# Semaphore set and helper functions of the fused four-stage kernel: attention-stage scores, linear-attention stage, and GELU stage on the scalar engine

A Trainium2 kernel in raw Bass, reviewed for correctness before it was run.

## The reference

~~~python
import numpy as np
import jax
import jax.numpy as jnp
def _softmax(x, axis=-1):
    return jax.nn.softmax(x, axis=axis)
def _gelu(x):
    return jax.nn.gelu(x, approximate=True)
def _silu(x):
    return jax.nn.silu(x)
def _sigmoid(x):
    return jax.nn.sigmoid(x)
def _layernorm(x, axis=-1, eps=1e-05):
    m = jnp.mean(x, axis=axis, keepdims=True)
    v = jnp.var(x, axis=axis, keepdims=True)
    return (x - m) / jnp.sqrt(v + eps)
def _scatter_add(tgt, idx, src, axis=0):
    return tgt.at[idx].add(src)
def _segment_sum(src, seg, n):
    return jax.ops.segment_sum(src, seg, n)
kernel_name = 'mk_seq_postln_d2_jaxref_r8_f47c53'
def setup_inputs(seed: int=0):
    np.random.seed(seed)
    _w = jnp.asarray
    def _L0_attn_setup():
        import jax, jax.numpy as jnp
        import numpy as np
        D_MODEL = 128
        N_HEADS = 16
        LOCAL_W = 128
        GLOBAL_W = 128
        LN_EPS = 1e-05
        def _mha(x, W_in, b_in, W_out, b_out, mask):
            B, T, D = x.shape
            hd = D // N_HEADS
            qkv = x @ W_in.T + b_in
            q, k, v = jnp.split(qkv, 3, axis=-1)
            def heads(t):
                return t.reshape(B, T, N_HEADS, hd).transpose(0, 2, 1, 3)
            q, k, v = (heads(q), heads(k), heads(v))
            scale = 1.0 / jnp.sqrt(jnp.asarray(hd, x.dtype))
            scores = jnp.einsum('bhqd,bhkd->bhqk', q, k) * scale + mask
            a = jax.nn.softmax(scores, axis=-1)
            o = jnp.einsum('bhqk,bhkd->bhqd', a, v).transpose(0, 2, 1, 3).reshape(B, T, D)
            return o @ W_out.T + b_out
        def _sliding_window_attn(q, W_in, b_in, W_out, b_out, window):
            B, S, D = q.shape
            nw = (S + window - 1) // window
            pad = nw * window - S
            if pad > 0:
                q = jnp.pad(q, ((0, 0), (0, pad), (0, 0)))
            qw = q.reshape(B * nw, window, D)
            mask = jnp.triu(jnp.ones((window, window), dtype=q.dtype), k=1)
            out = _mha(qw, W_in, b_in, W_out, b_out, mask)
            return out.reshape(B, nw * window, D)[:, :S, :]
        key = jax.random.key(seed)
        ks = jax.random.split(key, 12)
        D = D_MODEL
        s = 1.0 / np.sqrt(D)
        pl, _ = jnp.linalg.qr(jax.random.normal(ks[0], (D, D), jnp.float32))
        pg, _ = jnp.linalg.qr(jax.random.normal(ks[1], (D, D), jnp.float32))
        return {'x': jax.random.normal(ks[2], (2, 512, D), jnp.float32), 'proj_local': pl, 'proj_global': pg, 'Wl_in': jax.random.uniform(ks[3], (3 * D, D), jnp.float32, -s, s), 'bl_in': jnp.zeros((3 * D,), jnp.float32), 'Wl_out': jax.random.uniform(ks[4], (D, D), jnp.float32, -s, s), 'bl_out': jnp.zeros((D,), jnp.float32), 'Wg_in': jax.random.uniform(ks[5], (3 * D, D), jnp.float32, -s, s), 'bg_in': jnp.zeros((3 * D,), jnp.float32), 'Wg_out': jax.random.uniform(ks[6], (D, D), jnp.float32, -s, s), 'bg_out': jnp.zeros((D,), jnp.float32), 'fusion_w': jnp.ones((2,), jnp.float32), 'ln_gamma': jnp.ones((D,), jnp.float32), 'ln_beta': jnp.zeros((D,), jnp.float32)}
    _L0_attn_in = _L0_attn_setup()
    def _L0_ffn_setup():
        import jax, jax.numpy as jnp
        import numpy as np
        DIM = 128
        def _reference_tuple_inner(x, W_r, W_k, W_v, mu_r, mu_k):
            B, T, C = x.shape
            x_prev = jnp.concatenate([jnp.zeros((B, 1, C), x.dtype), x[:, :-1, :]], axis=1)
            xr = mu_r * x + (1.0 - mu_r) * x_prev
            xk = mu_k * x + (1.0 - mu_k) * x_prev
            r = jax.nn.sigmoid(jnp.einsum('btc,dc->btd', xr, W_r))
            k = jnp.einsum('btc,dc->btd', xk, W_k)
            k_act = jnp.square(jax.nn.relu(k))
            out = r * jnp.einsum('btc,dc->btd', k_act, W_v)
            new_state = x[:, -1, :]
            return (out, new_state)
        key = jax.random.key(seed)
        ks = jax.random.split(key, 6)
        B, T, C = (8, 256, DIM)
        x = jax.random.normal(ks[0], (B, T, C), dtype=jnp.float32)
        s = 1.0 / np.sqrt(C)
        W_r = jax.random.uniform(ks[1], (C, C), jnp.float32, -s, s)
        W_k = jax.random.uniform(ks[2], (C, C), jnp.float32, -s, s)
        W_v = jax.random.uniform(ks[3], (C, C), jnp.float32, -s, s)
        mu_r = jax.random.uniform(ks[4], (C,), jnp.float32)
        mu_k = jax.random.uniform(ks[5], (C,), jnp.float32)
        return {'x': x, 'W_r': W_r, 'W_k': W_k, 'W_v': W_v, 'mu_r': mu_r, 'mu_k': mu_k}
    _L0_ffn_in = _L0_ffn_setup()
    def _L1_attn_setup():
        import jax, jax.numpy as jnp
        import numpy as np
        EPS = 1e-06
        NUM_HEADS = 16
        def _phi(x):
            return jax.nn.elu(x) + 1.0
        key = jax.random.key(seed)
        ks = jax.random.split(key, 5)
        B, S, D = (2, 256, 128)
        scale = 1.0 / np.sqrt(D)
        return {'x': jax.random.normal(ks[0], (B, S, D), dtype=jnp.float32), 'Wq': jax.random.normal(ks[1], (D, D), dtype=jnp.float32) * scale, 'bq': jnp.zeros((D,), dtype=jnp.float32), 'Wk': jax.random.normal(ks[2], (D, D), dtype=jnp.float32) * scale, 'bk': jnp.zeros((D,), dtype=jnp.float32), 'Wv': jax.random.normal(ks[3], (D, D), dtype=jnp.float32) * scale, 'bv': jnp.zeros((D,), dtype=jnp.float32), 'Wo': jax.random.normal(ks[4], (D, D), dtype=jnp.float32) * scale, 'bo': jnp.zeros((D,), dtype=jnp.float32)}
    _L1_attn_in = _L1_attn_setup()
    def _L1_ffn_setup():
        import jax, jax.numpy as jnp
        import numpy as np
        D_IN, D_HID = (128, 512)
        def _ternary(key, shape):
            return jax.random.randint(key, shape, -1, 2).astype(jnp.float32)
        def _tlin(x, w, s):
            return jnp.einsum('bsi,oi->bso', x, w) * s
        key = jax.random.key(seed)
        ks = jax.random.split(key, 12)
        inv = lambda fan: 1.0 / np.sqrt(fan).astype(np.float32)
        return {'x': jax.random.normal(ks[0], (4, 256, D_IN), dtype=jnp.float32), 'w1_w': _ternary(ks[1], (D_HID, D_IN)), 'w1_s': jax.random.uniform(ks[2], (D_HID,), dtype=jnp.float32) * inv(D_IN), 'w2_w': _ternary(ks[3], (D_HID, D_IN)), 'w2_s': jax.random.uniform(ks[4], (D_HID,), dtype=jnp.float32) * inv(D_IN), 'h1_w': _ternary(ks[5], (D_HID, D_HID)), 'h1_s': jax.random.uniform(ks[6], (D_HID,), dtype=jnp.float32) * inv(D_HID), 'h2_w': _ternary(ks[7], (D_HID, D_HID)), 'h2_s': jax.random.uniform(ks[8], (D_HID,), dtype=jnp.float32) * inv(D_HID), 'w3_w': _ternary(ks[9], (D_IN, D_HID)), 'w3_s': jax.random.uniform(ks[10], (D_IN,), dtype=jnp.float32) * inv(D_HID)}
    _L1_ffn_in = _L1_ffn_setup()
    _d = {'L0_attn_x': _L0_attn_in['x'], 'L0_attn_proj_local': _L0_attn_in['proj_local'], 'L0_attn_proj_global': _L0_attn_in['proj_global'], 'L0_attn_Wl_in': _L0_attn_in['Wl_in'], 'L0_attn_bl_in': _L0_attn_in['bl_in'], 'L0_attn_Wl_out': _L0_attn_in['Wl_out'], 'L0_attn_bl_out': _L0_attn_in['bl_out'], 'L0_attn_Wg_in': _L0_attn_in['Wg_in'], 'L0_attn_bg_in': _L0_attn_in['bg_in'], 'L0_attn_Wg_out': _L0_attn_in['Wg_out'], 'L0_attn_bg_out': _L0_attn_in['bg_out'], 'L0_attn_fusion_w': _L0_attn_in['fusion_w'], 'L0_attn_ln_gamma': _L0_attn_in['ln_gamma'], 'L0_attn_ln_beta': _L0_attn_in['ln_beta'], 'L0_ffn_W_r': _L0_ffn_in['W_r'], 'L0_ffn_W_k': _L0_ffn_in['W_k'], 'L0_ffn_W_v': _L0_ffn_in['W_v'], 'L0_ffn_mu_r': _L0_ffn_in['mu_r'], 'L0_ffn_mu_k': _L0_ffn_in['mu_k'], 'L1_attn_Wq': _L1_attn_in['Wq'], 'L1_attn_bq': _L1_attn_in['bq'], 'L1_attn_Wk': _L1_attn_in['Wk'], 'L1_attn_bk': _L1_attn_in['bk'], 'L1_attn_Wv': _L1_attn_in['Wv'], 'L1_attn_bv': _L1_attn_in['bv'], 'L1_attn_Wo': _L1_attn_in['Wo'], 'L1_attn_bo': _L1_attn_in['bo'], 'L1_ffn_w1_w': _L1_ffn_in['w1_w'], 'L1_ffn_w1_s': _L1_ffn_in['w1_s'], 'L1_ffn_w2_w': _L1_ffn_in['w2_w'], 'L1_ffn_w2_s': _L1_ffn_in['w2_s'], 'L1_ffn_h1_w': _L1_ffn_in['h1_w'], 'L1_ffn_h1_s': _L1_ffn_in['h1_s'], 'L1_ffn_h2_w': _L1_ffn_in['h2_w'], 'L1_ffn_h2_s': _L1_ffn_in['h2_s'], 'L1_ffn_w3_w': _L1_ffn_in['w3_w'], 'L1_ffn_w3_s': _L1_ffn_in['w3_s']}
    _x0 = _d['L0_attn_x']
    _d['L0_attn_x'] = jax.random.normal(jax.random.fold_in(jax.random.key(seed), 1), (8, 1024, 128), dtype=_x0.dtype)
    del _x0
    return _d
def reference(L0_attn_x, L0_attn_proj_local, L0_attn_proj_global, L0_attn_Wl_in, L0_attn_bl_in, L0_attn_Wl_out, L0_attn_bl_out, L0_attn_Wg_in, L0_attn_bg_in, L0_attn_Wg_out, L0_attn_bg_out, L0_attn_fusion_w, L0_attn_ln_gamma, L0_attn_ln_beta, L0_ffn_W_r, L0_ffn_W_k, L0_ffn_W_v, L0_ffn_mu_r, L0_ffn_mu_k, L1_attn_Wq, L1_attn_bq, L1_attn_Wk, L1_attn_bk, L1_attn_Wv, L1_attn_bv, L1_attn_Wo, L1_attn_bo, L1_ffn_w1_w, L1_ffn_w1_s, L1_ffn_w2_w, L1_ffn_w2_s, L1_ffn_h1_w, L1_ffn_h1_s, L1_ffn_h2_w, L1_ffn_h2_s, L1_ffn_w3_w, L1_ffn_w3_s):
    def _L0_attn_ref(x, proj_local, proj_global, Wl_in, bl_in, Wl_out, bl_out, Wg_in, bg_in, Wg_out, bg_out, fusion_w, ln_gamma, ln_beta):
        import jax, jax.numpy as jnp
        import numpy as np
        D_MODEL = 128
        N_HEADS = 16
        LOCAL_W = 128
        GLOBAL_W = 128
        LN_EPS = 1e-05
        def _mha(x, W_in, b_in, W_out, b_out, mask):
            B, T, D = x.shape
            hd = D // N_HEADS
            qkv = x @ W_in.T + b_in
            q, k, v = jnp.split(qkv, 3, axis=-1)
            def heads(t):
                return t.reshape(B, T, N_HEADS, hd).transpose(0, 2, 1, 3)
            q, k, v = (heads(q), heads(k), heads(v))
            scale = 1.0 / jnp.sqrt(jnp.asarray(hd, x.dtype))
            scores = jnp.einsum('bhqd,bhkd->bhqk', q, k) * scale + mask
            a = jax.nn.softmax(scores, axis=-1)
            o = jnp.einsum('bhqk,bhkd->bhqd', a, v).transpose(0, 2, 1, 3).reshape(B, T, D)
            return o @ W_out.T + b_out
        def _sliding_window_attn(q, W_in, b_in, W_out, b_out, window):
            B, S, D = q.shape
            nw = (S + window - 1) // window
            pad = nw * window - S
            if pad > 0:
                q = jnp.pad(q, ((0, 0), (0, pad), (0, 0)))
            qw = q.reshape(B * nw, window, D)
            mask = jnp.triu(jnp.ones((window, window), dtype=q.dtype), k=1)
            out = _mha(qw, W_in, b_in, W_out, b_out, mask)
            return out.reshape(B, nw * window, D)[:, :S, :]
        lqs = x @ proj_local
        gqs = x @ proj_global
        local_out = _sliding_window_attn(lqs, Wl_in, bl_in, Wl_out, bl_out, LOCAL_W)
        global_out = _sliding_window_attn(gqs, Wg_in, bg_in, Wg_out, bg_out, GLOBAL_W)
        w = jax.nn.softmax(fusion_w, axis=0)
        fused = w[0] * local_out + w[1] * global_out
        mu = jnp.mean(fused, axis=-1, keepdims=True)
        var = jnp.mean(jnp.square(fused - mu), axis=-1, keepdims=True)
        return (fused - mu) * jax.lax.rsqrt(var + LN_EPS) * ln_gamma + ln_beta
    def _L0_ffn_ref(x, W_r, W_k, W_v, mu_r, mu_k):
        import jax, jax.numpy as jnp
        import numpy as np
        DIM = 128
        def _reference_tuple_inner(x, W_r, W_k, W_v, mu_r, mu_k):
            B, T, C = x.shape
            x_prev = jnp.concatenate([jnp.zeros((B, 1, C), x.dtype), x[:, :-1, :]], axis=1)
            xr = mu_r * x + (1.0 - mu_r) * x_prev
            xk = mu_k * x + (1.0 - mu_k) * x_prev
            r = jax.nn.sigmoid(jnp.einsum('btc,dc->btd', xr, W_r))
            k = jnp.einsum('btc,dc->btd', xk, W_k)
            k_act = jnp.square(jax.nn.relu(k))
            out = r * jnp.einsum('btc,dc->btd', k_act, W_v)
            new_state = x[:, -1, :]
            return (out, new_state)
        return _reference_tuple_inner(x, W_r, W_k, W_v, mu_r, mu_k)[0]
    def _L1_attn_ref(x, Wq, bq, Wk, bk, Wv, bv, Wo, bo):
        import jax, jax.numpy as jnp
        import numpy as np
        EPS = 1e-06
        NUM_HEADS = 16
        def _phi(x):
            return jax.nn.elu(x) + 1.0
        B, S, D = x.shape
        H = NUM_HEADS
        hd = D // H
        q = (x @ Wq.T + bq).reshape(B, S, H, hd).transpose(0, 2, 1, 3)
        k = (x @ Wk.T + bk).reshape(B, S, H, hd).transpose(0, 2, 1, 3)
        v = (x @ Wv.T + bv).reshape(B, S, H, hd).transpose(0, 2, 1, 3)
        q = _phi(q)
        k = _phi(k)
        kv_cum = jnp.cumsum(k[..., :, None] * v[..., None, :], axis=2)
        k_cum = jnp.cumsum(k, axis=2)
        num = jnp.einsum('bhsd,bhsde->bhse', q, kv_cum)
        den = jnp.einsum('bhsd,bhsd->bhs', q, k_cum)
        out = num / (den[..., None] + EPS)
        out = out.transpose(0, 2, 1, 3).reshape(B, S, D)
        return out @ Wo.T + bo
    def _L1_ffn_ref(x, w1_w, w1_s, w2_w, w2_s, h1_w, h1_s, h2_w, h2_s, w3_w, w3_s):
        import jax, jax.numpy as jnp
        import numpy as np
        D_IN, D_HID = (128, 512)
        def _ternary(key, shape):
            return jax.random.randint(key, shape, -1, 2).astype(jnp.float32)
        def _tlin(x, w, s):
            return jnp.einsum('bsi,oi->bso', x, w) * s
        h = jax.nn.silu(_tlin(x, w1_w, w1_s)) * _tlin(x, w2_w, w2_s)
        h = jax.nn.gelu(_tlin(h, h1_w, h1_s), approximate=False)
        h = jax.nn.gelu(_tlin(h, h2_w, h2_s), approximate=False)
        return _tlin(h, w3_w, w3_s)
    x = L0_attn_x
    x = _layernorm(x + _L0_attn_ref(x, L0_attn_proj_local, L0_attn_proj_global, L0_attn_Wl_in, L0_attn_bl_in, L0_attn_Wl_out, L0_attn_bl_out, L0_attn_Wg_in, L0_attn_bg_in, L0_attn_Wg_out, L0_attn_bg_out, L0_attn_fusion_w, L0_attn_ln_gamma, L0_attn_ln_beta), axis=-1)
    x = _layernorm(x + _L0_ffn_ref(x, L0_ffn_W_r, L0_ffn_W_k, L0_ffn_W_v, L0_ffn_mu_r, L0_ffn_mu_k), axis=-1)
    x = _layernorm(x + _L1_attn_ref(x, L1_attn_Wq, L1_attn_bq, L1_attn_Wk, L1_attn_bk, L1_attn_Wv, L1_attn_bv, L1_attn_Wo, L1_attn_bo), axis=-1)
    x = _layernorm(x + _L1_ffn_ref(x, L1_ffn_w1_w, L1_ffn_w1_s, L1_ffn_w2_w, L1_ffn_w2_s, L1_ffn_h1_w, L1_ffn_h1_s, L1_ffn_h2_w, L1_ffn_h2_s, L1_ffn_w3_w, L1_ffn_w3_s), axis=-1)
    return x
_drawn_inputs = setup_inputs
def setup_inputs(seed=0):
    import zlib
    import numpy as np
    out = dict(_drawn_inputs(seed))
    spreads = {'L0_attn_bl_in': (0.0, 0.1),
     'L0_attn_bl_out': (0.0, 0.1),
     'L0_attn_bg_in': (0.0, 0.1),
     'L0_attn_bg_out': (0.0, 0.1),
     'L0_attn_fusion_w': (1.0, 0.6),
     'L0_attn_ln_gamma': (1.0, 0.2),
     'L0_attn_ln_beta': (0.0, 0.1),
     'L1_attn_bq': (0.0, 0.8),
     'L1_attn_bk': (0.0, 0.8),
     'L1_attn_bv': (0.0, 0.1),
     'L1_attn_bo': (0.0, 0.1)}
    factors = {'L0_ffn_W_r': 3.113,
     'L0_ffn_mu_r': 8.0,
     'L1_attn_Wq': 6.597,
     'L1_attn_Wk': 3.847,
     'L1_ffn_w1_w': 8.0,
     'L1_ffn_w1_s': 8.0,
     'L1_ffn_w2_w': 8.0,
     'L1_ffn_w2_s': 8.0,
     'L1_ffn_h1_w': 8.0,
     'L1_ffn_h1_s': 8.0,
     'L1_ffn_h2_w': 8.0,
     'L1_ffn_h2_s': 8.0,
     'L1_ffn_w3_w': 8.0,
     'L1_ffn_w3_s': 8.0}
    for name, (base, spread) in spreads.items():
        noise = np.random.default_rng([zlib.crc32(name.encode()), seed]).standard_normal(out[name].shape)
        drawn = base * np.exp(spread * noise) if base else spread * noise
        out[name] = jnp.asarray(drawn.astype(out[name].dtype))
    for name, factor in factors.items():
        out[name] = (out[name] * factor).astype(out[name].dtype)
    return out
~~~

## The kernel before

This version passed the check below.

Parts that the change does not touch are left out, as marked.

~~~python
from contextlib import ExitStack
import numpy as np
import concourse.bass as bass
from concourse import mybir
F32 = mybir.dt.float32
BF16 = mybir.dt.bfloat16
F16 = mybir.dt.float16
I32 = mybir.dt.int32
F32R = mybir.dt.float32r
ALU = mybir.AluOpType
ACT = mybir.ActivationFunctionType
AX = mybir.AxisListType
P = 128
BATCH, SEQ = 8, 1024
TILES = BATCH * SEQ // P
UNITS = 2 * TILES
PER_BATCH = SEQ // P
HEADS, HD = 16, 8
RING = 4
J = 4
G = HEADS // J
HIDDEN = 512
HC = HIDDEN // P
GT = 4
GROUPS = TILES // GT
NE = HD + 1
EPS = 1e-5
EPS_LINEAR = 1e-6
VP = 3
NV = VP * HD + 1
SHIFT = 4.875
SPLIT = [(0, 6), (6, 11), (11, 16)]
# ... lines 33 to 36 left out
PIECE = W4_END // BATCH
C_ID, C_UT, C_LT, C_ONE, C_TRI = 0, P, 2 * P, 3 * P, 4 * P
C_MQ = C_TRI + P
C_MK = C_MQ + J
C_MM = C_MK + G
C_END = C_MM + HEADS
def constants():
# ... lines 44 to 50 left out
    for j in range(J):
        c[:, C_MQ + j] = (p // HD % J == j) * np.float32(1 / np.sqrt(np.float32(HD)))
        c[:, C_MK + j] = p // (J * HD) == j
        for g in range(G):
            c[[J * HD * g + j, J * HD * g + HD + j], C_MM + J * g + j] = 1.0
    return c
def wait(eng, sem, value):
    if not isinstance(value, int) or value > 0:
        eng.wait_ge(sem, value)
class Chain:
    def __init__(self, eng, sem):
        self.eng, self.sem, self.base, self.k, self.past = eng, sem, 0, 0, 0
    def __call__(self, ins):
        self.k += 1
        ins.then_inc(self.sem, 1)
        self.eng.wait_ge(self.sem, self.past + (self.base + self.k))
    def before(self, passed, links):
        self.base, self.k = self.base + self.k, 0
# ... lines 69 to 72 left out
def there(t, count=TILES):
    return not isinstance(t, int) or 0 <= t < count
def windows(eng, steps, chain=None, links=0):
    for w in (-1, 0, 1):
# ... lines 77 to 86 left out
def tile_of(X, t):
    return X[:, bass.ds(t, 1), :].rearrange("p a n -> p (a n)")
def build(nc, a, out):
    with ExitStack() as ctx:
        def sb(name, shape, dt=F32):
            return ctx.enter_context(nc.sbuf_tensor(name, shape, dt))
        def sem(name):
            return ctx.enter_context(nc.semaphore(name))
        psum = [ctx.enter_context(nc.psum_tensor(f"bank{i}", [P, 512], F32)) for i in range(8)]
        X = sb("X", [P, TILES, P])
# ... lines 97 to 107 left out
        def load(name, shape, src):
            t = sb(name, shape)
            loads.append((t[:], src))
            return t
        loads.append((cst[:], a["cst"]))
        projT = [load(f"projT{b}", [P, P], a[f"projT{b}"]) for b in range(2)]
# ... lines 114 to 143 left out
        s3 = load("s3", [P, P], a["w3_s"].partition_broadcast(P))
        first_in, weights_in, x_in, consts_ready = sem("first_in"), sem("weights_in"), sem("x_in"), sem("consts_ready")
        setup_pe, setup_act, setup_dve = sem("setup_pe"), sem("setup_act"), sem("setup_dve")
        w4_in, w4_high, w4_ready = sem("w4_in"), sem("w4_high"), sem("w4_ready")
        low_counted, low_known = sem("low_counted"), sem("low_known")
        dve_own, pool_own, act_own = sem("dve_own"), sem("pool_own"), sem("act_own")
        stored = sem("stored")
        x_tok = a["x"].rearrange("(t p) n -> p t n", p=P)
        xT_win = a["xT"].rearrange("p (t n) -> p t n", n=P)
# ... lines 153 to 159 left out
        fb1 = sb("fb1", [P, P])
        bsplit = sb("bsplit", [P, 4, P], BF16)
        fsplit = sb("fsplit", [P, 2, 4, P])
        st6 = sb("st6", [P, GT, 6])
        rs = sb("rs", [P, GT])
        mvp = [sb(f"mvp{i}", [P, GT, 2]) for i in range(2)]
        xg = sb("xg", [P, GT * P])
        zt = [sb(f"zt{i}", [P, GT, P]) for i in range(2)]
        own_stage = ctx.enter_context(ExitStack())
        def st(name, shape, dt=F32):
            return own_stage.enter_context(nc.sbuf_tensor(name, shape, dt))
        xTw = st("xTw", [P, P])
        qx = [st(f"qx{i}", [P, J, P]) for i in range(RING)]
        kz = [st(f"kz{i}", [P, G, P]) for i in range(RING)]
        qxb = [st(f"qxb{i}", [P, J, P], F32R) for i in range(RING)]
        kzb = [st(f"kzb{i}", [P, G, P], F32R) for i in range(RING)]
        v32 = [st(f"v32{i}", [P, HEADS, HD]) for i in range(2)]
        vr = st("vr", [P, HEADS, HD])
        vs = [st(f"vs{i}", [P, HEADS, NV], BF16) for i in range(2)]
        m32 = [st(f"m32{i}", [P, J, G]) for i in range(2)]
        mx = [st(f"mx{i}", [P, P], BF16) for i in range(2)]
        mxT = [st(f"mxT{i}", [P, P], BF16) for i in range(2)]
        probs = st("probs", [P, 2, G, J * P])
        pr = [[probs[:, i, g, :].rearrange("p (j q) -> p j q", j=J) for g in range(G)] for i in range(2)]
        prh = st("prh", [P, 2, G, J * P], F16)
        prl = st("prl", [P, 2, G, J * P], F16)
        osum = [st(f"osum{i}", [P, HEADS, HD]) for i in range(2)]
        rec = [st(f"rec{i}", [P, HEADS]) for i in range(2)]
        on = [st(f"on{i}", [P, P]) for i in range(2)]
        onT = [st(f"onT{i}", [P, P]) for i in range(2)]
        fused = st("fused", [P, P])
        mv = st("mv", [P, GT, 2])
        mv2 = st("mv2", [P, GT, 2])
        rs2 = st("rs2", [P, GT])
        z1 = st("z1", [P, P])
        xT_in = sem("xT_in")
        qkv_done, qkv_read = sem("qkv_done"), sem("qkv_read")
        q_ready, k_ready, bf_ready = sem("q_ready"), sem("k_ready"), sem("bf_ready")
        v_ready, m_reduced, lo_ready = sem("v_ready"), sem("m_reduced"), [sem("lo_pool"), sem("lo_dve")]
        high_ready = sem("high_ready")
        mq_done, max_ready = sem("mq_done"), sem("max_ready")
        mT_done, mxT_ready = sem("mT_done"), sem("mxT_ready")
        s_done, probs_ready = sem("s_done"), sem("probs_ready")
        o_done, o_read, on_ready = sem("o_done"), sem("o_read"), sem("on_ready")
        oT_done, onT_ready = sem("oT_done"), sem("onT_ready")
        y_done, y_stats, y_read = sem("y_done"), sem("y_stats"), sem("y_read")
        z_ready, z_stats, x1_ready = sem("z_ready"), sem("z_stats"), sem("x1_ready")
        PJ, M, S, OB, TR, Y = psum[0], psum[1:3], psum[3:5], psum[5], psum[6], psum[7]
        own_stage.close()
        xs = [st(f"xs{h}", [P, 1 + GT * P]) for h in range(2)]
        xmix = [[st(f"xmix{h}{i}", [P, GT * P]) for i in range(2)] for h in range(2)]
        tmp = [st(f"tmp{i}", [P, GT * P]) for i in range(2)]
        ka = st("ka", [P, GT * P])
        th = st("th", [P, GT * P])
        w4 = st("w4", [P, W4_END])
        w4_loads = [(w4[:, W4_DOWN:W4_END].rearrange("p (c n) -> p c n", n=P), a["w3T"].rearrange("(c p) n -> p c n", p=P))]
        for n, at, rows in (("w1T", W4_UP, P), ("w2T", W4_UP + HIDDEN, P), ("h1T", W4_H1, HIDDEN), ("h2T", W4_H2, HIDDEN)):
            cols = slice(at, at + rows // P * HIDDEN)
            w4_loads.append((w4[:, cols].rearrange("p (c n) -> p c n", n=HIDDEN), a[n].rearrange("(c p) n -> p c n", p=P)))
        f_xg, f_tr, f_xs, f_mix, f_k, f_ka, f_r, f_th, f_v, f_z, f_stats, x2_ready = map(sem, (
            "f_xg", "f_tr", "f_xs", "f_mix", "f_k", "f_ka", "f_r", "f_th", "f_v", "f_z", "f_stats", "x2_ready"))
        own_stage.close()
        xg3 = [st(f"xg3{i}", [P, P]) for i in range(2)]
        xT3 = st("xT3", [P, P])
        relu3 = [st(f"relu3{i}", [P, 2, P]) for i in range(2)]
        ex3 = [st(f"ex3{i}", [P, 2, P]) for i in range(2)]
        va3 = [st(f"va3{i}", [P, HEADS, NE]) for i in range(2)]
        phi = [st(f"phi{i}", [P, 2, P]) for i in range(4)]
        kv = [st(f"kv{i}", [P, HEADS, NE, HD]) for i in range(2)]
        kvh = [st(f"kvh{i}", [P, HEADS, NE, HD], F32R) for i in range(2)]
        kvl = [st(f"kvl{i}", [P, HEADS, NE, HD], F32R) for i in range(2)]
        prod = st("prod", [P, HEADS, NE, HD])
        num = st("num", [P, HEADS, NE])
        rec3 = st("rec3", [P, HEADS])
        den3 = st("den3", [P, HEADS])
        o3 = st("o3", [P, P])
        oT3 = st("oT3", [P, P])
        z3 = [st(f"z3{i}", [P, P]) for i in range(2)]
        (l_xg, l_tr, l_xT, l_qkv, l_qread, l_phi, l_kv, l_kvh, l_kvl, l_kvl2, l_cum, l_ones, l_num, l_den, l_rec,
         l_read, l_yread, l_o, l_oT, l_oTs, l_y, l_z, l_stats, x3_ready) = map(sem, (
            "l_xg", "l_tr", "l_xT", "l_qkv", "l_qread", "l_phi", "l_kv", "l_kvh", "l_kvl", "l_kvl2", "l_cum", "l_ones", "l_num", "l_den", "l_rec",
            "l_read", "l_yread", "l_o", "l_oT", "l_oTs", "l_y", "l_z", "l_stats", "x3_ready"))
        own_stage.close()
        xTh = st("xTh", [P, GT * P], F32R)
        xTl = st("xTl", [P, GT * P], F32R)
        th4 = [st(f"th4{i}", [P, GT * P]) for i in range(2)]
        t4 = [st(f"t4{i}", [P, GT * P]) for i in range(2)]
        gated = [st(f"gated{i}", [P, GT * P]) for i in range(2)]
        hid = [st(f"hid{i}", [P, GT * P]) for i in range(2)]
        (hah, hal, hbh, hbl, hch, hcl) = [st(n, [P, HC, GT * P], F32R) for n in ("hah", "hal", "hbh", "hbl", "hch", "hcl")]
        y4 = st("y4", [P, GT, P])
        (g_xg, g_tr, g_xTh, g_xT, g_u, g_th, g_v, g_gate, g_hah, g_ha, g_l1, g_act1, g_hb, g_l2, g_act2, g_hc, g_y, g_yread, g_z,
         g_stats, x4_ready) = map(sem, (
            "g_xg", "g_tr", "g_xTh", "g_xT", "g_u", "g_th", "g_v", "g_gate", "g_hah", "g_ha", "g_l1", "g_act1", "g_hb", "g_l2",
            "g_act2", "g_hc", "g_y", "g_yread", "g_z", "g_stats", "x4_ready"))
        block = ctx.enter_context(nc.Block())
        @block.sync
        def _(sp):
            for dst, src in first_loads[::2]:
                sp.dma_start(dst, src).then_inc(first_in, 16)
            sp.dma_start(xTw[:], xT_win[:, 0, :]).then_inc(xT_in, 16)
            for b in range(BATCH):
                ts = slice(b * PER_BATCH, (b + 1) * PER_BATCH)
                sp.dma_start(X[:, ts, :], x_tok[:, ts, :]).then_inc(x_in, 16)
            for dst, src in loads:
                sp.dma_start(dst, src).then_inc(weights_in, 16)
            with sp.Fori(1, TILES) as w:
                sp.wait_ge(qkv_done, 2 * w)
                sp.dma_start(xTw[:], xT_win[:, bass.ds(w, 1), :].rearrange("p a n -> p (a n)")).then_inc(xT_in, 16)
            sp.wait_ge(x1_ready, TILES)
            for dst, src in w4_loads:
                sp.dma_start(dst, src).then_inc(w4_in, 16)
            with sp.Fori(0, GROUPS) as g:
                sp.wait_ge(x4_ready, g + 1)
                sp.dma_start(out_tok[:, bass.ds(g * GT, GT), :], X[:, bass.ds(g * GT, GT), :]).then_inc(stored, 16)
            sp.wait_ge(stored, 16 * GROUPS)
        @block.tensor
        def _(pe):
            pe.wait_ge(first_in, 16 * len(first_loads))
            for b in range(2):
                pe.matmul(psum[b][:, 0:3 * P], projT[b][:], winT[b][:], start=True, stop=True).then_inc(setup_pe, 1)
            pe.wait_ge(consts_ready, 1)
            def project(u, b):
                if b == 0:
# ... lines 284 to 298 left out
            def scores(u, b, r, g):
# ... lines 300 to 306 left out
                for j in range(J):
                    pe.matmul(s[:, j * P:(j + 1) * P], pick_b[:, J * g + j, :], mxT[b][:], start=False, stop=False)
                pe.matmul(s, ident_b[:], tri_b[:].rearrange("p j q -> p (j q)"), start=False, stop=True).then_inc(s_done, 1)
            def values(u, b, g):
                if g == 0:
# ... lines 312 to 322 left out
            def turn_out(u, b):
                pe.wait_ge(on_ready, u + 1)
                pe.wait_ge(mxT_ready, u + 3 if there(u + 2, UNITS) else UNITS)
                wait(pe, onT_ready, u)
                pe.transpose(TR[:, 0:P], on[b][:], ident).then_inc(oT_done, 1)
# ... lines 328 to 401 left out
            def turn_x3(t, k):
                pe.wait_ge(l_xg, t + 1)
                wait(pe, l_xT, t)
                pe.transpose(XT[:, 0:P], xg3[k % 2][:], ident).then_inc(l_tr, 1)
            def project3(t):
                pe.wait_ge(l_xT, t + 1)
                wait(pe, l_qread, t)
                pe.matmul(QKV[:, 0:3 * P], ones_b[:], b3[:, 0:3, :].rearrange("p c n -> p (c n)"), start=True, stop=False)
                pe.matmul(QKV[:, 0:3 * P], xT3[:], wqkvT[:].rearrange("p c n -> p (c n)"),
                          start=False, stop=True).then_inc(l_qkv, 1)
            def sums(k, part, matrix, start):
                lo, hi = SPLIT[part]
                for kvx in (kvh, kvl):
                    mm = pe.matmul(SUMS[part][:, 0:(hi - lo) * NE * HD], matrix[:],
                                   kvx[k % 2][:, lo:hi].rearrange("p h e d -> p (h e d)"),
                                   start=start and kvx is kvh, stop=True, skip_group_check=True)
                return mm
            def upto(t, k, part):
                if part != 1:
                    pe.wait_ge((l_kvl, None, l_kvl2)[part], t + 1)
                wait(pe, l_read, 3 * (t - 1) + part + 1)
                sums(k, part, upper_r, start=k == 0).then_inc(l_cum, 1)
            def behind(t, k, part):
                pe.wait_ge(l_read, 3 * t + part + 1)
                sums(k, part, lower_r, start=False)
            def turn_o3(t):
                pe.wait_ge(l_o, t + 1)
                wait(pe, l_oTs, t)
                pe.transpose(OT[:, 0:P], o3[:], ident).then_inc(l_oT, 1)
            def out_project3(t):
                pe.wait_ge(l_oTs, t + 1)
                wait(pe, l_yread, t)
                pe.matmul(Y3[:, 0:P], ones_b[:], b3[:, 3, :], start=True, stop=False)
                pe.matmul(Y3[:, 0:P], oT3[:], woT[:], start=False, stop=True).then_inc(l_y, 1)
            def batch3(n):
                for k in range(PER_BATCH):
# ... lines 438 to 461 left out
            U4, V4, L4, T4, Y4 = psum[0:2], psum[2:4], psum[4:6], psum[6], psum[7]
            pe.wait_ge(x3_ready, TILES)
            pe.wait_ge(low_known, 1)
            def products(bank, pairs, parts, turned=False, ready=None):
                for c, (w, x) in enumerate(pairs):
                    if ready:
                        pe.wait_ge(ready[0], ready[1] + (c + 1))
                    for n, (i, j) in enumerate(parts):
                        ab = (x[j], w[i]) if turned else (w[i], x[j])
                        mm = pe.matmul(bank, *ab, start=c == 0 and n == 0, stop=c == len(pairs) - 1 and n == len(parts) - 1)
                return mm
            def turn_x4(g):
                pe.wait_ge(g_xg, g + 1)
# ... lines 475 to 485 left out
            def hidden(g, o, parts, at, high, low, ready, done, read, read_before):
                if o >= 2:
                    pe.wait_ge(read, HC * g + o - 1)
                else:
                    wait(pe, read_before, HC * (g - (done is g_l1)) + o + 3)
                pairs = []
                for c in range(HC):
                    cols = slice(at + c * HIDDEN + o * P, at + c * HIDDEN + (o + 1) * P)
                    pairs.append(((w4h[:, cols], w4l[:, cols]), (high[:, c, :], low[:, c, :])))
                products(L4[o % 2][:], pairs, parts, ready=(ready, HC * g) if o == 0 else None).then_inc(done, 1)
            def down(g, parts):
                pe.wait_ge(g_hc, HC * g + HC)
                wait(pe, g_yread, g)
                for t in range(GT):
                    ts, pairs = slice(t * P, (t + 1) * P), []
                    for c in range(HC):
                        cols = slice(W4_DOWN + c * P, W4_DOWN + (c + 1) * P)
                        pairs.append(((w4h[:, cols], w4l[:, cols]), (hch[:, c, ts], hcl[:, c, ts])))
                    mm = products(Y4[:, ts], pairs, parts, turned=True)
                mm.then_inc(g_y, 1)
            def steps(g, parts):
                ahead = there(g + 1, GROUPS)
                for o in range(HC):
                    hidden(g, o, parts, W4_H1, hah, hal, g_ha, g_l1, g_act1, g_act2)
                    if ahead and o in (1, 2):
                        up(g + 1, o - 1, parts)
                if there(g - 1, GROUPS):
                    down(g - 1, parts)
                for o in range(HC):
                    hidden(g, o, parts, W4_H2, hbh, hbl, g_hb, g_l2, g_act2, g_act1)
                    if ahead and o < 2:
                        up(g + 1, o + 2, parts)
                    if o == 2 and there(g + 2, GROUPS):
                        turn_x4(g + 2)
            def groups(parts):
                turn_x4(0)
                for o in range(HC):
                    up(0, o, parts)
                turn_x4(1)
                steps(0, parts)
                with pe.Fori(1, GROUPS - 2) as g:
                    steps(g, parts)
                steps(GROUPS - 2, parts)
                steps(GROUPS - 1, parts)
                down(GROUPS - 1, parts)
            with pe.If(pe.value_load(low_count[:].bitcast(I32)) != 0):
                groups([(0, 0), (0, 1), (1, 0)])
            with pe.Else():
                groups([(0, 0), (0, 1)])
        @block.scalar
        def _(act):
            for dst, src in first_loads[1::2]:
                act.dma_start(dst, src).then_inc(first_in, 16)
            act.wait_ge(setup_dve, 1)
            act.activation(fsm[:, 4:6], fsm[:, 2:4], ACT.Exp).then_inc(setup_act, 1)
            def exp_scores(u, b, g):
                act.wait_ge(s_done, G * u + g + 1)
                act.activation(probs[:, b, g, :], S[g % 2][:], ACT.Exp).then_inc(probs_ready, 1)
                act.activation(prh[:, b, g, :], S[g % 2][:], ACT.Exp).then_inc(high_ready, 1)
            def read_out(u, b):
                act.wait_ge(oT_done, u + 1)
                act.activation(onT[b][:], TR[:, 0:P], ACT.Copy).then_inc(onT_ready, 1)
            def round_qk(u, r):
                act.wait_ge(q_ready, u + 1)
                act.activation(qxb[r][:], qx[r][:], ACT.Copy).then_inc(bf_ready, 1)
                act.wait_ge(k_ready, u + 1)
                act.activation(kzb[r][:], kz[r][:], ACT.Copy).then_inc(bf_ready, 1)
            def steps(w, i):
                for b in range(2):
                    u, r = 2 * w + b, 2 * i + b
                    if there(u, UNITS):
                        exp_scores(u, b, 0)
                    if there(u - 2, UNITS):
                        read_out(u - 2, b)
                    if there(u, UNITS):
                        exp_scores(u, b, 1)
                        exp_scores(u, b, 2)
                    if there(u + 2, UNITS):
                        round_qk(u + 2, (r + 2) % RING)
                    if there(u, UNITS):
                        exp_scores(u, b, 3)
            windows(act, steps)
            K2, R2, T2 = psum[0], psum[1], psum[3]
            own = Chain(act, act_own)
            act.wait_ge(x1_ready, TILES)
            def stage_x(g, turned, ready):
                wait(act, turned, g)
                act.activation(xg[:].rearrange("p (t n) -> p t n", t=GT), X[:, bass.ds(GT * g, GT), :], ACT.Copy).then_inc(ready, 1)
            def read_xT2(g, h):
                act.wait_ge(f_tr, g + 1)
                wait(act, f_mix, g - 1)
                if h:
                    act.activation(xs[1][:, 0:1], xs[0][:, GT * P:GT * P + 1], ACT.Copy)
                act.activation(xs[h][:, 1:1 + GT * P], T2[:], ACT.Copy).then_inc(f_xs, 1)
            def group2(g, h):
                act.wait_ge(f_k, g + 1)
                wait(act, f_v, g)
                own(act.activation(ka[:], K2[:], ACT.Relu))
                act.activation(ka[:], ka[:], ACT.Square).then_inc(f_ka, 1)
                if there(g + 2, GROUPS):
# ... lines 586 to 614 left out
            XT, QKV, OT = psum[0], psum[1], psum[5]
            act.wait_ge(x2_ready, GROUPS)
            act.wait_ge(low_known, 1)
            def stage_x3(t, k):
                wait(act, l_tr, t - 1)
                act.activation(xg3[k % 2][:], tile_of(X, t), ACT.Copy).then_inc(l_xg, 1)
            def read_x3(t):
                act.wait_ge(l_tr, t + 1)
                wait(act, l_qkv, t)
                act.activation(xT3[:], XT[:, 0:P], ACT.Copy).then_inc(l_xT, 1)
            def features(t, k):
                act.wait_ge(l_qkv, t + 1)
                wait(act, l_phi, t - 1)
                wait(act, l_kv, t - 1)
                qk = QKV[:, 0:2 * P].rearrange("p (c n) -> p c n", c=2)
                act.activation(relu3[k % 2][:], qk, ACT.Relu)
                act.activation(ex3[k % 2][:], qk, ACT.Exp)
                act.activation(va3[k % 2][:, :, 0:HD], QKV[:, 2 * P:3 * P].rearrange("p (h d) -> p h d", d=HD),
                               ACT.Copy).then_inc(l_qread, 1)
            def round_kv(t, k):
                act.wait_ge(l_kv, t + 1)
                wait(act, l_cum, 3 * (t - 1) + 1)
                act.activation(kvh[k % 2][:], kv[k % 2][:], ACT.Copy).then_inc(l_kvh, 1)
            def read_o3(t):
                act.wait_ge(l_oT, t + 1)
                wait(act, l_y, t)
                act.activation(oT3[:], OT[:, 0:P], ACT.Copy).then_inc(l_oTs, 1)
            def batch3(n):
                for k in range(PER_BATCH):
                    t = PER_BATCH * n + k
                    if there(t + 1):
                        round_kv(t + 1, k + 1)
                    if there(t + 2):
                        features(t + 2, k + 2)
                    if there(t - 1):
                        read_o3(t - 1)
                    if there(t + 3):
                        read_x3(t + 3)
                    if there(t + 4):
                        stage_x3(t + 4, k)
            stage_x3(0, 0)
            stage_x3(1, 1)
            act.wait_ge(l_ones, 1)
            read_x3(0)
            stage_x3(2, 0)
            features(0, 0)
            read_x3(1)
            stage_x3(3, 1)
            features(1, 1)
            read_x3(2)
            round_kv(0, 0)
            batch3(0)
            with act.Fori(1, BATCH - 1) as n:
                batch3(n)
            batch3(BATCH - 1)
            read_o3(TILES - 1)
            U4, L4, T4 = psum[0:2], psum[4:6], psum[6]
            act.wait_ge(x3_ready, TILES)
            def read_x4(g):
                act.wait_ge(g_tr, g + 1)
                act.activation(xTh[:], T4[:], ACT.Copy).then_inc(g_xTh, 1)
            def gate_tanh(g, o):
                act.wait_ge(g_u, HC * g + o + 1)
                wait(act, g_gate, HC * g + o - 1)
                act.activation(th4[o % 2][:], U4[o % 2][:], ACT.Tanh, scale=halfs[:, 0, o:o + 1]).then_inc(g_th, 1)
            def round_gated(g, o):
                act.wait_ge(g_gate, HC * g + o + 1)
                act.activation(hah[:, o, :], gated[o % 2][:], ACT.Copy).then_inc(g_hah, 1)
            def gelu(g, o, high, i, done, split, ready):
                act.wait_ge(done, HC * g + o + 1)
                wait(act, split, HC * g + o - 1)
                if o < 2:
                    wait(act, split_other(split), HC * (g - (split is g_hb)) + o + 3)
                scale = scol[:, i, o:o + 1]
                act.activation(hid[o % 2][:], L4[o % 2][:], ACT.Gelu, scale=scale)
                act.activation(high[:, o, :], L4[o % 2][:], ACT.Gelu, scale=scale).then_inc(ready, 1)
            def split_other(split):
                return g_hc if split is g_hb else g_hb
            def steps(g):
                ahead = there(g + 1, GROUPS)
                for o in range(HC):
                    gelu(g, o, hbh, 2, g_l1, g_hb, g_act1)
                    if ahead and o in (1, 2):
                        gate_tanh(g + 1, o - 1)
                if ahead:
                    round_gated(g + 1, 0)
                    round_gated(g + 1, 1)
                for o in range(HC):
                    gelu(g, o, hch, 3, g_l2, g_hc, g_act2)
                    if ahead and o < 2:
                        gate_tanh(g + 1, o + 2)
                    if ahead and o in (1, 2):
                        round_gated(g + 1, o + 1)
                if there(g + 2, GROUPS):
                    read_x4(g + 2)
                if there(g + 3, GROUPS):
                    stage_x(g + 3, g_tr, g_xg)
            stage_x(0, g_tr, g_xg)
            read_x4(0)
            stage_x(1, g_tr, g_xg)
            gate_tanh(0, 0)
            gate_tanh(0, 1)
            round_gated(0, 0)
            gate_tanh(0, 2)
            round_gated(0, 1)
            gate_tanh(0, 3)
            round_gated(0, 2)
            round_gated(0, 3)
            read_x4(1)
            stage_x(2, g_tr, g_xg)
            steps(0)
            with act.Fori(1, GROUPS - 3) as g:
                steps(g)
            for g in range(GROUPS - 3, GROUPS):
                steps(g)
        @block.vector
        def _(dve):
            link = Chain(dve, dve_own)
            dve.memset(half[:], -0.5)
            dve.memset(eps[:], EPS)
# ... lines 735 to 758 left out
            def over(mask, n):
                return cst[:, mask:mask + n].unsqueeze(2).to_broadcast([P, n, P])
            def copies(bank, n):
                return bank.unsqueeze(1).to_broadcast([P, n, P])
            def read_qkv(u, b, r):
                dve.wait_ge(qkv_done, u + 1)
# ... lines 765 to 781 left out
            def low_part(u, b, g):
                dve.wait_ge(high_ready, G * u + g + 1)
                dve.tensor_tensor(prl[:, b, g, :], probs[:, b, g, :], prh[:, b, g, :], ALU.subtract).then_inc(lo_ready[1], 1)
            def read_max(u, b):
                dve.wait_ge(mT_done, u + 1)
# ... lines 787 to 834 left out
            LINKS = 4
# ... lines 836 to 886 left out
            LINKS = 6
# ... lines 888 to 899 left out
            def elu(t, k):
                dve.wait_ge(l_qread, t + 1)
                dve.scalar_tensor_tensor(out=phi[k % 4][:], in0=ex3[k % 2][:], scalar=1.0, in1=relu3[k % 2][:],
                                         op0=ALU.min, op1=ALU.add).then_inc(l_phi, 1)
            def low_kv(t, k):
                dve.wait_ge(l_kvh, t + 1)
                hs = slice(0, SPLIT[1][1])
                dve.tensor_tensor(kvl[k % 2][:, hs], kv[k % 2][:, hs], kvh[k % 2][:, hs].bitcast(F32), ALU.subtract).then_inc(l_kvl, 1)
            def attend(t, k, part):
                lo, hi = SPLIT[part]
                n = hi - lo
                dve.wait_ge(l_cum, 3 * t + part + 1)
                if part == 0:
                    dve.wait_ge(l_phi, t + 1)
                q = phi[k % 4][:, 0, lo * HD:hi * HD].rearrange("p (h d) -> p h d", d=HD)
                dve.tensor_tensor(prod[:, lo:hi], SUMS[part][:, 0:n * NE * HD].rearrange("p (h e d) -> p h e d", e=NE, d=HD),
                                  q.unsqueeze(2).to_broadcast([P, n, NE, HD]), ALU.mult).then_inc(l_read, 1)
            def finish(t, k):
                quotient, residual, i = there(t), there(t - 1), (k - 1) % 2
                if quotient:
                    dve.wait_ge(l_read, 3 * t + 3)
                    dve.tensor_reduce(num[:], prod[:], AX.X, ALU.add).then_inc(l_num, 1)
                if residual:
                    dve.wait_ge(l_y, t)
                    wait(dve, x3_ready, t - 2)
                    dve.tensor_tensor(z3[i][:], Y3[:, 0:P], tile_of(X, t - 1), ALU.add).then_inc(l_yread, 1)
                if quotient:
                    dve.wait_ge(l_num, t + 1)
                    dve.tensor_scalar(den3[:].unsqueeze(2), num[:, :, HD:NE], EPS_LINEAR, None, ALU.add).then_inc(l_den, 1)
                if residual:
                    dve.wait_ge(l_yread, t)
                    dve.bn_stats(st6[:, 0, :], z3[i][:])
                if quotient:
                    dve.wait_ge(l_den, t + 1)
                    dve.reciprocal(rec3[:], den3[:]).then_inc(l_rec, 1)
                if residual:
                    dve.drain()
                    dve.bn_aggr(mvp[i][:, 0, :], st6[:, 0, :]).then_inc(l_stats, 1)
                if quotient:
                    dve.wait_ge(l_rec, t + 1)
                    wait(dve, l_oT, t)
                    dve.tensor_tensor(o3[:].rearrange("p (h d) -> p h d", d=HD), num[:, :, 0:HD],
                                      rec3[:].unsqueeze(2).to_broadcast([P, HEADS, HD]), ALU.mult).then_inc(l_o, 1)
            def batch3(n):
                for k in range(PER_BATCH):
# ... lines 945 to 954 left out
            for i in range(2):
                ins = dve.memset(va3[i][:], 1.0)
            ins.then_inc(l_ones, 1)
            elu(0, 0)
            elu(1, 1)
# ... lines 960 to 990 left out
            def steps(g):
                ahead = there(g + 1, GROUPS)
                for o in range(HC):
                    low_hidden(g, o, hbh, hbl, g_act1, g_hb)
                    if ahead and o in (1, 2):
                        gate(g + 1, o - 1)
                for o in range(HC):
                    low_hidden(g, o, hch, hcl, g_act2, g_hc)
                    if ahead and o < 2:
                        gate(g + 1, o + 2)
                    if o == 2 and there(g - 1, GROUPS):
                        residual4(g - 1)
                if there(g + 2, GROUPS):
                    low_x(g + 2)
            dve.wait_ge(x3_ready, TILES)
            low_x(0)
            for o in range(HC):
# ... lines 1008 to 1010 left out
            LINKS = HC
# ... lines 1012 to 1019 left out
        def _(pool):
# ... lines 1021 to 1025 left out
            def spread(col):
                return col.unsqueeze(2).to_broadcast([P, col.shape[1], P])
            def inner_norm(w):
                if isinstance(w, int) and w == 0:
# ... lines 1030 to 1054 left out
            def low_part(u, b, g):
                pool.wait_ge(high_ready, G * u + g + 1)
                pool.tensor_tensor(prl[:, b, g, :], probs[:, b, g, :], prh[:, b, g, :], ALU.subtract).then_inc(lo_ready[0], 1)
            def steps(w, i):
                for b in range(2):
# ... lines 1060 to 1067 left out
            LINKS = 2 * (7 + 2 * 3)
# ... lines 1069 to 1077 left out
            def copy(dst, src, row=None):
                one = ones if len(src.shape) == 2 else ones.unsqueeze(1).to_broadcast([P, src.shape[1], P])
                rows = slice(0, P) if row is None else slice(row, row + 1)
                return pool.tensor_tensor(dst[rows], src[rows], one[rows], ALU.mult)
# ... lines 1082 to 1096 left out
            def products(t, k):
                pool.wait_ge(l_phi, t + 1)
                wait(pool, l_kvl, t - 1)
                wait(pool, l_kvl2, t - 1)
                pool.tensor_tensor(kv[k % 2][:], va3[k % 2][:].unsqueeze(3).to_broadcast([P, HEADS, NE, HD]),
                                   phi[k % 4][:, 1, :].rearrange("p (h d) -> p h d", d=HD).unsqueeze(2)
                                   .to_broadcast([P, HEADS, NE, HD]), ALU.mult).then_inc(l_kv, 1)
            def low_kv(t, k):
                pool.wait_ge(l_kvh, t + 1)
                hs = slice(SPLIT[2][0], HEADS)
                pool.tensor_tensor(kvl[k % 2][:, hs], kv[k % 2][:, hs], kvh[k % 2][:, hs].bitcast(F32), ALU.subtract).then_inc(l_kvl2, 1)
            def batch3(n):
                for k in range(PER_BATCH):
# ... lines 1110 to 1121 left out
            LINKS = 2 * PER_BATCH
# ... lines 1123 to 1139 left out
            LINKS = 2
# ... lines 1141 to 1146 left out
def kernel(**inputs):
# ... lines 1148 to 1173 left out
    dram = {n: nc.dram_tensor(f"in_{n}", t.shape, mybir.dt.from_np(t.dtype), kind="ExternalInput").ap()
            for n, t in arrays.items()}
    out = nc.dram_tensor("out_y", [BATCH * SEQ, P], F32, kind="ExternalOutput").ap()
# ... lines 1177 to 1180 left out
~~~

## The change

The edit tidies the kernel's synchronisation without changing its arithmetic. It drops the semaphores `probs_ready` and `l_z`, because `high_ready` already announces both exponentials of a score group and the linear-attention residual is announced by `l_yread` and `l_stats`. It also folds the one-line helper `split_other` into its only call in `gelu`. Instruction order, buffers and every other wait stay as they were.

~~~diff
--- before.py
+++ after.py
@@ -198,9 +198,9 @@
         v_ready, m_reduced, lo_ready = sem("v_ready"), sem("m_reduced"), [sem("lo_pool"), sem("lo_dve")]
         high_ready = sem("high_ready")
         mq_done, max_ready = sem("mq_done"), sem("max_ready")
         mT_done, mxT_ready = sem("mT_done"), sem("mxT_ready")
-        s_done, probs_ready = sem("s_done"), sem("probs_ready")
+        s_done = sem("s_done")
         o_done, o_read, on_ready = sem("o_done"), sem("o_read"), sem("on_ready")
         oT_done, onT_ready = sem("oT_done"), sem("onT_ready")
         y_done, y_stats, y_read = sem("y_done"), sem("y_stats"), sem("y_read")
         z_ready, z_stats, x1_ready = sem("z_ready"), sem("z_stats"), sem("x1_ready")
@@ -235,11 +235,12 @@
         o3 = st("o3", [P, P])
         oT3 = st("oT3", [P, P])
         z3 = [st(f"z3{i}", [P, P]) for i in range(2)]
         (l_xg, l_tr, l_xT, l_qkv, l_qread, l_phi, l_kv, l_kvh, l_kvl, l_kvl2, l_cum, l_ones, l_num, l_den, l_rec,
-         l_read, l_yread, l_o, l_oT, l_oTs, l_y, l_z, l_stats, x3_ready) = map(sem, (
-            "l_xg", "l_tr", "l_xT", "l_qkv", "l_qread", "l_phi", "l_kv", "l_kvh", "l_kvl", "l_kvl2", "l_cum", "l_ones", "l_num", "l_den", "l_rec",
-            "l_read", "l_yread", "l_o", "l_oT", "l_oTs", "l_y", "l_z", "l_stats", "x3_ready"))
+         l_read, l_yread, l_o, l_oT, l_oTs, l_y, l_stats, x3_ready) = map(sem, (
+            "l_xg", "l_tr", "l_xT", "l_qkv", "l_qread", "l_phi", "l_kv", "l_kvh", "l_kvl", "l_kvl2", "l_cum", "l_ones",
+            "l_num", "l_den", "l_rec",
+            "l_read", "l_yread", "l_o", "l_oT", "l_oTs", "l_y", "l_stats", "x3_ready"))
         own_stage.close()
         xTh = st("xTh", [P, GT * P], F32R)
         xTl = st("xTl", [P, GT * P], F32R)
         th4 = [st(f"th4{i}", [P, GT * P]) for i in range(2)]
@@ -539,9 +540,9 @@
             act.wait_ge(setup_dve, 1)
             act.activation(fsm[:, 4:6], fsm[:, 2:4], ACT.Exp).then_inc(setup_act, 1)
             def exp_scores(u, b, g):
                 act.wait_ge(s_done, G * u + g + 1)
-                act.activation(probs[:, b, g, :], S[g % 2][:], ACT.Exp).then_inc(probs_ready, 1)
+                act.activation(probs[:, b, g, :], S[g % 2][:], ACT.Exp)
                 act.activation(prh[:, b, g, :], S[g % 2][:], ACT.Exp).then_inc(high_ready, 1)
             def read_out(u, b):
                 act.wait_ge(oT_done, u + 1)
                 act.activation(onT[b][:], TR[:, 0:P], ACT.Copy).then_inc(onT_ready, 1)
@@ -683,14 +684,12 @@
             def gelu(g, o, high, i, done, split, ready):
                 act.wait_ge(done, HC * g + o + 1)
                 wait(act, split, HC * g + o - 1)
                 if o < 2:
-                    wait(act, split_other(split), HC * (g - (split is g_hb)) + o + 3)
+                    wait(act, g_hc if split is g_hb else g_hb, HC * (g - (split is g_hb)) + o + 3)
                 scale = scol[:, i, o:o + 1]
                 act.activation(hid[o % 2][:], L4[o % 2][:], ACT.Gelu, scale=scale)
                 act.activation(high[:, o, :], L4[o % 2][:], ACT.Gelu, scale=scale).then_inc(ready, 1)
-            def split_other(split):
-                return g_hc if split is g_hb else g_hb
             def steps(g):
                 ahead = there(g + 1, GROUPS)
                 for o in range(HC):
                     gelu(g, o, hbh, 2, g_l1, g_hb, g_act1)
~~~

## The check

The check is the build for the chip, then a run in the instruction-level simulator with its race detector on. The run must end, and the outputs must be finite and agree with the reference within bounds. The ways it can end:

A. it passes
B. a data race: two accesses to the same memory (SBUF, PSUM or DRAM) that nothing orders, a PSUM bank conflict among them
C. a semaphore race: a wait that different increments can meet, or an increment or clear that is not ordered with a wait and can change what the wait sees
D. deadlock or hang: instructions wait on each other for ever, whether the build finds the cycle, the simulator stops, or the run times out
E. NaN or inf turns up in an output or on the way
F. wrong values: finite, but they differ from the reference by more than the check allows
G. a read of memory that was never written or still holds another tile's data, or an access out of bounds
H. the build refuses the kernel: no space, an operand or instruction that the hardware rules do not allow, or a check of the builder such as low-precision accumulation
I. the chip stops the program with an error

## The review, before the run

**`probs`, the riskiest buffer.** ACT writes `probs[:, b, g, :]`, now with no increment, and then `prh[:, b, g, :]` with `.then_inc(high_ready, 1)`. The readers shown are the two `low_part` functions on DVE and Pool. Both wait `high_ready >= G * u + g + 1` and nothing else.

They did so before the change as well, so the ordering the detector accepted was already "second activation complete, hence first complete". The Trainium skill's PSUM page says ScalarE's queue is strict FIFO and that an increment attached to an engine instruction fires on its completion.

The kernel already relies on this elsewhere. `relu3` and `ex3` in `features` carry no increment; only the third activation raises `l_qread`, and `elu` reads both after that wait. `hid` in `gelu` is also announced by the next activation. No ACT instruction reads `probs`, so no same-engine chain link is needed for a read of it.

**`high_ready` counts.** There are four increments per unit and `UNITS` = 128, so 512 in all. The wait for (u, g) is 4u+g+1, which is the position of that pair's `prh` write. The edit does not shift it.

**PSUM banks `S[g % 2]`.** Two activations read each bank before PE may write group g+2. PE's guard in `scores` lies in the omitted lines. A wait on `probs_ready` for the same group would have released the bank while the `prh` activation was still reading it. The earlier version passed with the race detector on, so the guard is very likely `high_ready` or something later. A wait on a later group's `probs_ready` would also have been sound, and the code shown cannot strictly exclude it.

**Reuse of `probs` two units later.** ACT has no direct wait on the subtracts. Its trigger is `s_done`, which comes from PE. Ordering back to the readers can go through PE's waits on the low parts; an increment made by ACT's own earlier write could not show that the readers had finished. Removing it therefore does not weaken reuse. The same holds when the memory passes to stage 2, which starts behind `x1_ready`.

**`l_z`.** In the visible linear-attention code, `z3[i]` is written with `l_yread`, read by `bn_stats` after `wait_ge(l_yread, t)`, and announced onward by `l_stats`. Buffer reuse is guarded by `wait(dve, x3_ready, t - 2)`. No visible line waits on or raises `l_z`.

**Tuple unpacking.** The old tuple had 24 targets. The new one has 15 + 8 = 23, and the string list has 12 + 3 + 8 = 23. The order matches name by name, with `l_y, l_stats, x3_ready` at the end of both. No semaphore is bound to the wrong name.

**`gelu`.** `g_hc if split is g_hb else g_hb` is the body of the removed helper, used as a complete argument. The threshold is unchanged. For layer one with o = 0 it is 4(g−1)+3 on `g_hc`; for layer two it is 4g+3 on `g_hb`. The only visible call of `split_other` is the one replaced.

**Deadlock.** Removing an increment hangs the run only if something still waits for it, and removing the Python name would make such a wait a `NameError` at build time. Fewer semaphores are allocated, so the semaphore limit is not approached.

**Values, shapes, dtypes, uninitialised reads.** No operand, slice, engine or function changes, so the numerics are identical and `low_part` still subtracts the same fp16 copy from the same fp32 exponential.

**Least trusted place.** The omitted bodies of `scores` and `values`, and the omitted Pool lines of the linear stage, deserve the least trust. A leftover mention of `probs_ready` or `l_z` there would stop the build. The visible consumers all use `high_ready`, `l_yread` and `l_stats`, and no visible line outside the edited ones mentions either dropped name.

Chances: A 95%, B 1%, C 0.5%, D 0.5%, E 0.3%, F 0.4%, G 0.3%, H 1.8%, I 0.2%.

Forecast: A

## The result

The version passed the check.

## Which parts matter

Each of these was run through the same check:

- the change without its part at lines 202 to 202 (from `s_done, probs_ready = sem("s_done"), sem("probs_ready")`) of the kernel before: passed the check
- the change without its part at lines 239 to 241 (from `l_read, l_yread, l_o, l_oT, l_oTs, l_y, l_z, l_stats, x3_ready) = map(`) of the kernel before: passed the check

## Why

**What the run settles.** The whole change passed, and so did two variants, one that keeps each dropped semaphore. With the declaration at line 202 left as it was, `probs_ready` exists but is never raised, since its only shown increment is gone. A reached wait on it for a positive value could then never have been met. That run ended, so no executed instruction depends on it.

The full version, where the name no longer exists, also built. Code that named `probs_ready` while the kernel was being written out would have stopped there. The full run says the same of `l_z`; the change removed no increment of `l_z`, so the variant that keeps it adds nothing here. This closes the review's doubt about the lines left out.

**`probs` and `prh`.** In `exp_scores`, ACT writes `probs[:, b, g, :]` first. It then writes `prh[:, b, g, :]` with `.then_inc(high_ready, 1)`. Both shown `low_part` functions wait for `high_ready` at `G * u + g + 1` before they read the two buffers.

The count is one increment per group, G = 4 per unit and 512 over 128 units. The value 4u+g+1 is therefore reached by that group's `prh` write. That instruction comes later in the same in-order queue, and the run with the race detector on accepted its completion as covering the `probs` write too. Those waits were the same before the change; `probs_ready` added nothing to them.

Three slips here would have done harm (none run):
- Raising `high_ready` on the first activation instead of the second would let `low_part` read `prh` while ACT is still writing it.
- Raising it on both would give two counts per group, so consumers would pass early.
- Dropping the increment of the second activation would leave `high_ready` at zero, and `low_part` would never start.

**The score banks.** Both activations read `S[g % 2]`. PE may refill that bank only after the second read. Its guard is not in the lines shown; part of `scores` and its callers are left out. The runs show that it does not use `probs_ready`. Which semaphore it does use is not shown.

**The semaphore tuple.** Targets bind by position. Both sides fell from 24 to 23, and the name `l_z` left the same place in each. Dropping it from one side only would have failed at the unpacking. The variant that restores `l_z` to both sides passed as well.

In the visible code, `z3[i]` is ordered by `l_yread` before `bn_stats`. Reuse of `z3[i]` is held by `wait(dve, x3_ready, t - 2)`.

**The wait in `gelu`.** The inlined expression is the body of the removed helper, and the count is unchanged. For layer one, chunk o < 2 of group g waits for `g_hc` at 4(g−1)+o+3. That is chunk o+2 of layer two in the previous group, the last user of `hid[o % 2]`. For layer two it waits for `g_hb` at 4g+o+3, which is chunk o+2 of layer one in the same group.

Swapping the two branches would have failed (not run). In layer two, ACT comes first in code order, at its wait before chunk 0. It would wait for `g_hc` at 4g+3. DVE's `low_hidden(g, o, hch, hcl, g_act2, g_hc)` for chunk 2 stands behind it and needs ACT's own chunk 2 of the same layer. ACT would wait for work that only it can start. In layer one, the wait on `g_hb` at 4(g−1)+o+3 repeats the count of `wait(act, split, HC * g + o - 1)`. It would no longer protect `hid` from the previous group's second layer.

**Not settled.** The bodies of `scores`, `values` and `low_hidden` are not fully shown. Their exact guards are inferred from the pass and from the arguments of the calls.

## On a chip

The pass leaves open whether, on a chip, the `probs` write has always landed when the later `prh` activation raises `high_ready`. The Trainium skill's PSUM page gives ScalarE a strict FIFO queue and says that an increment attached to an engine instruction fires on its completion; that supports the order, but no measurement shown covers this pair of activations. Nothing shown was run on a chip.

## The review in hindsight

The forecast was right. The step that decided it was the reading of `exp_scores` against both `low_part` functions: the readers "wait `high_ready >= G * u + g + 1` and nothing else", and did so before the change. The dropped increment therefore carried no order that a shown reader used.

The count of 15 + 8 targets against 12 + 3 + 8 strings ruled out a failed unpacking, and the name-by-name comparison ruled out a wrong binding. The review also named correctly what a leftover use would do: stop the build.

One statement is only half shown. "`hid` in `gelu` is also announced by the next activation" is right about the increment in `gelu`, but the wait inside `low_hidden` is left out. The calls, with `g_act1` and `g_act2` as arguments, suggest it. Nothing in the conclusion rests on it.

For the inlined choice in `gelu`, the review compared text and gave thresholds. That was enough to show that the branches were not swapped. It did not say which earlier use of `hid` each threshold protects, which is what shows why a swap would fail.

## What to carry to other kernels

When an increment is removed, list every reader of the memory it announced and every later writer of the memory it released, and find the wait that each one uses. Check which instruction meets that wait: here it is a later instruction of the same in-order queue, with one increment per step, and the race detector accepted it. A semaphore that is still declared but never raised turns a forgotten wait for a positive value into a hang once it is reached, while removing its name makes the build stop at the wait if it reaches that line. When a helper that picks a semaphore is folded into its call, work out for each branch which earlier use the count protects.
